# A change to a kernel

A Trainium2 kernel in raw Bass. Each change is traced through the code before it is run; then its result is given, and at the end why.

## The inputs

From the reference program:

~~~python
kernel_name = 'mk_gnn_preln_d4_gnn_r8_1c03f0'
~~~

The reference program's inputs, by name, type and shape:

~~~text
x: float32 [12500, 64]
src: int32 [200000]
dst: int32 [200000]
edge_attr_32: float32 [200000, 32]
edge_type_16: int32 [200000]
L0_gnn_weight: float32 [16, 64, 64]
L0_gnn_h_bias: float32 [64]
L0_gnn_loop_weight: float32 [64, 64]
L1_gnn_W: float32 [64, 128]
L1_gnn_b: float32 [64]
L2_gnn_W1: float32 [160, 128]
L2_gnn_b1: float32 [128]
L2_gnn_W2: float32 [128, 64]
L2_gnn_b2: float32 [64]
L2_gnn_Wn: float32 [64, 64]
L2_gnn_bn: float32 [64]
L3_gnn_u: float32 [256, 64]
L3_gnn_W1: float32 [96, 128]
L3_gnn_b1: float32 [128]
L3_gnn_W2: float32 [192, 64]
L3_gnn_b2: float32 [64]
~~~

## The kernel

This version passes the check below. Parts that the changes do not touch are left out, as marked.

~~~python
from contextlib import ExitStack
import concourse.bass as bass
from concourse import mybir
F32 = mybir.dt.float32
BF16 = mybir.dt.bfloat16
I32 = mybir.dt.int32
ALU = mybir.AluOpType
ACT = mybir.ActivationFunctionType
AX = mybir.AxisListType
DVE_ENGINE = mybir.EngineType.DVE
SP_ENGINE = mybir.EngineType.SP
ACT_ENGINE = mybir.EngineType.Activation
PE_ENGINE = mybir.EngineType.PE
P = 128
# ... lines 15 to 25 left out
ACC_W = NPAD + P
PAIRS = NB // 2
TILES = 4
GE = P * TILES
PER = 8
SLOTS = 4
ITERS = -(-E // (GE * PER))
G = ITERS * PER
CH = -(-G // P)
# ... lines 35 to 62 left out
DENSE_EDGES = DENSE_1 * GE
TAIL_EDGES = (DENSE_3 - DENSE_1) * GE
DENSE_CH = -(-DENSE_3 // P)
HI = NPAD // P
CUTS = 2
HALF_ROWS = 50
UNIT_COLS = 10
WIDEST = 7
STRIP_COLS = 128
HOT_END = HI * WIDEST
HOT_W = HOT_END + (2 * HALF_ROWS - HI) * WIDEST
ROW_STEP = 16
SRC_BITS = 14
SPARE_ROWS = 32
GAP = SPARE_ROWS * ROW_STEP
TABLE_ROWS = (DENSE_EDGES + GAP + TAIL_EDGES) // ROW_STEP + SPARE_ROWS
PACKED = (TABLE_ROWS - 1) * ROW_STEP + P
NO_NODE = 1 << 16
# ... lines 81 to 86 stand in the diff
    for n, (cols, shapes) in enumerate(PANEL_STRIPS + TAIL_STRIPS):
        if n == len(PANEL_STRIPS):
            node, gap = TAIL_NODE, -tile % P
        panels.append((cols, len(shapes), node, at))
        for shape in shapes:
            begin, col = len(frames), 0
            for width, tiles, count in shape:
                assert width <= WIDEST
                if runs and runs[-1][1:3] == (width, tiles) and n != len(PANEL_STRIPS):
                    runs[-1] = runs[-1][:3] + (runs[-1][3] + count, runs[-1][4])
                else:
                    runs.append((node, width, tiles, count, tile + gap))
                for _ in range(count):
                    frames.append((width, tiles, col, tile))
                    col, node, tile = col + width, node + width, tile + tiles
            assert col == cols <= STRIP_COLS
# ... lines 103 to 122 left out
TILE_WIDTH = [width for width, tiles, _, _ in FRAMES for _ in range(tiles)]
UNIT_TILES = [held[-1][3] + held[-1][1] for _, held in UNITS]
QUADS = [range(t, min(t + TILES, HEAD_TILES)) for t in range(0, HEAD_TILES, TILES)]
QUADS += [range(t, min(t + TILES, COUNT_TILES)) for t in range(HEAD_TILES, COUNT_TILES, TILES)]
QUAD_OF = [k for k, tiles in enumerate(QUADS) for _ in tiles]
LIST_CH = -(-LISTED // P)
# ... lines 129 to 131 left out
SPANS = ((29, 8), (72, 16), (116, 24), (164, 32), (201, 40), (242, 48), (290, 56), (335, 64), (380, 72), (384, 80),
         (G, P))
def span_of(group):
    return next(span for end, span in SPANS if group < end)
assert NB % 2 == 0 and GE == 512 and DENSE_1 % PER == 0 and DENSE_3 % PER == 0
def gnn_program(nc, x, src, dst, edge_attr, edge_type, w_rel, b_rel, w_loop, w_sum, b_sum,
# ... lines 138 to 147 left out
    list_table = nc.dram_tensor("list_table", [TABLE_ROWS, P], I32).ap()
    with ExitStack() as ctx:
        def sb(name, shape, dt=F32, scope=ctx):
            return scope.enter_context(nc.sbuf_tensor(name, shape, dt))
# ... lines 152 to 160 left out
        acc = sb("acc", [P, ACC_W])
        rel_dst = sb("rel_dst", [P, (G + PER) * TILES])
        idx_src = sb("idx_src", [P, (G + PER) * TILES], I32)
        base_row = sb("base_row", [1, CH * P], I32)
        ordered_row = sb("ordered_row", [1, CH * P], I32)
# ... lines 166 to 189 left out
        idx_rel = sb("idx_rel", [P, (G + PER) * TILES], I32, layer0)
        low_key = sb("low_key", [P, LIST_CH * P], BF16, layer0)
        frame_key = sb("frame_key", [P, LIST_CH * P], F32, layer0)
# ... lines 193 to 196 left out
        early_room = sb("early_room", [P, HALF_ROWS * STRIP_COLS], F32, layer0)
        early_x = early_room[:, 0:EARLY * TILES * D].rearrange("p (g u f) -> p g u f", g=EARLY, u=TILES)
        rel_key = sb("rel_key", [P, EARLY * TILES], F32, layer0)
        early_row = sb("early_row", [1, EARLY], I32, layer0)
        table_stored = nc.alloc_semaphore(name="table_stored")
        lists_in = nc.alloc_semaphore(name="lists_in")
        early_in = nc.alloc_semaphore(name="early_in")
# ... lines 204 to 209 left out
        env = locals()
# ... lines 211 to 220 left out
def setup(nc, sem, env):
# ... lines 222 to 226 left out
    w_edge, acc, base_row, passes = env["w_edge"], env["acc"], env["base_row"], env["passes"]
# ... lines 228 to 236 left out
    span_summed = sem("setup_span_summed")
    lists_ready = sem("setup_lists_ready")
    rows_made = sem("setup_rows_made")
    pack_ready = sem("setup_pack_ready")
    packed_stored = sem("setup_packed_stored")
    firsts_ready = sem("setup_firsts_ready")
    search_ready = sem("setup_search_ready")
    rows_turned = sem("setup_rows_turned")
    ready_made = sem("setup_ready_made")
    turned = sem("setup_turned")
    evacuated = sem("setup_evacuated")
    schedule_made = sem("setup_schedule_made")
    with ExitStack() as scope:
        def sb(name, shape, dt=F32):
            return scope.enter_context(nc.sbuf_tensor(name, shape, dt))
# ... lines 252 to 259 stand in the diff
        typ_f = sb("typ_f", [P, 1, GE])
        late = sb("late", [P, 1])
        first = sb("first", [P, CH])
        base_f = sb("base_f", [P, CH])
        in_span = sb("in_span", [P, 2])
        all_in = sb("all_in", [P, 1])
        low_end, high_end = ACC_W - DENSE_CH * GE - 3 * LIST_CH * P, ACC_W - DENSE_CH * GE
        packed_i = acc[:, high_end:ACC_W].bitcast(I32).rearrange("p (c e) -> p c e", c=DENSE_CH)
        pad_i = sb("pad_i", [1, PACKED - DENSE_EDGES - GAP - TAIL_EDGES], I32)
        tile_rows = acc[0:1, low_end:high_end].rearrange("a (t c) -> a t c", t=3)
        first_wide = acc[:, 0:DENSE_CH * P].rearrange("p (c m) -> p c m", c=DENSE_CH)
        tile_cols = acc[0:3 * LIST_CH, DENSE_CH * P:(DENSE_CH + 1) * P]
        group_of = sb("group_of", [P, CH])
        span = sb("span", [P, CH])
        lowest = sb("lowest", [P, CH])
        last_f = sb("last_f", [P, 1])
        ones = sb("ones", [P, P])
        part = sb("part", [P, 1])
        w_sum_raw = sb("w_sum_raw", [D, 2 * D])
        w0 = sb("w0", [P, D + RELS * D])
# ... lines 280 to 285 stand in the diff
        sum_ps = scope.enter_context(nc.psum_tensor("sum_ps", [P, 512], F32))
        w_ps = scope.enter_context(nc.psum_tensor("w_ps", [P, 512], F32))
        search_ps = scope.enter_context(nc.psum_tensor("search_ps", [P, 512], F32))
        full_rows = E // (P * GE) * P * GE
        tail_rows = (E - full_rows) // GE
        tail_edges = E - full_rows - tail_rows * GE
        full_windows = N // P
        tail_nodes = N - full_windows * P
        idx_src, idx_rel, rel_dst = env["idx_src"], env["idx_rel"], env["rel_dst"]
        count_iota, control, ordered, masked = (env["count_iota"], env["control"], env["ordered"],
                                                env["masked"])
        list_cols = env["list_cols"]
        packed, list_table = env["packed"], env["list_table"]
        table_stored, first_row = env["table_stored"], env["first_row"]
        passes_f, ordered_row, spare = env["passes_f"], env["ordered_row"], env["spare"]
        fast = ordered[0]
        rel_key, early_row = env["rel_key"], env["early_row"]
        lists = ([(idx_src, src_f, c) for c in range(CH)] + [(idx_rel, row_f, c) for c in range(CH)]
                 + [(rel_dst, off_f, c) for c in range(CH)] + [(rel_key, key_f, 0)])
        with nc.Block() as block:
            @block.gpsimd
            def _(pool):
                nc.gpsimd.memset(raw_dst[:, CH - 1, :], int(PAD_DST)).then_inc(zeroed, 1)
                nc.gpsimd.memset(raw_src[:, CH - 1, :], 0).then_inc(zeroed, 1)
                nc.gpsimd.memset(raw_typ[:, CH - 1, :], 0).then_inc(zeroed, 1)
# ... lines 311 to 324 left out
                nc.gpsimd.iota(group_of[:, :], [[P, CH]], base=0, channel_multiplier=1,
                               allow_small_or_imprecise_dtypes=True).then_inc(const_ready, 1)
                nc.gpsimd.iota(count_iota[:, :], [[1, HI * WIDEST]], base=0, channel_multiplier=0,
                               allow_small_or_imprecise_dtypes=True).then_inc(const_ready, 1)
                nc.gpsimd.memset(pad_i[:, :], NO_NODE << SRC_BITS).then_inc(rows_made, 1)
                for unused in (slice(HEAD_TILES, HEAD_CH * P), slice(LISTED, LIST_CH * P)):
                    nc.gpsimd.memset(tile_rows[:, 0, unused], float(NPAD)).then_inc(rows_made, 1)
                    nc.gpsimd.memset(tile_rows[:, 1:3, unused], 0.0).then_inc(rows_made, 1)
                for node, width, tiles, count, tile in RUNS:
                    to = slice(tile, tile + tiles * count)
                    nc.gpsimd.iota(tile_rows[:, 0, to].rearrange("a (f t) -> a f t", t=tiles),
                                   [[width, count], [0, tiles]], base=node, channel_multiplier=0,
                                   allow_small_or_imprecise_dtypes=True).then_inc(rows_made, 1)
                    nc.gpsimd.memset(tile_rows[:, 1, to], float(width)).then_inc(rows_made, 1)
                    if tiles == 1:
                        nc.gpsimd.memset(tile_rows[:, 2, to], 0.0).then_inc(rows_made, 1)
                    else:
# ... lines 342 to 347 stand in the diff
                for raw, edges in edge_lists:
                    sp.dma_start(raw[:, 0:CH - 1, :],
                                 edges[0:full_rows].rearrange("(c g e) -> g c e", g=P, e=GE)
                                 ).then_inc(edges_loaded, 16)
                sp.wait_ge(zeroed, 3)
                for raw, edges in edge_lists:
                    sp.dma_start(raw[0:tail_rows, CH - 1, :],
                                 edges[full_rows:full_rows + tail_rows * GE].rearrange("(g e) -> g e", e=GE)
                                 ).then_inc(edges_loaded, 16)
                    sp.dma_start(raw[tail_rows:tail_rows + 1, CH - 1, 0:tail_edges],
                                 edges[E - tail_edges:E].rearrange("(a e) -> a e", a=1)
                                 ).then_inc(edges_loaded, 16)
                sp.wait_ge(zeroed, 7)
                loads = []
                bias = lambda b: b.rearrange("(a f) -> a f", a=1)
# ... lines 363 to 394 left out
                whole = (DENSE_CH - 1) * P
                sp.dma_start(packed[0:whole * GE].rearrange("(c g e) -> g c e", g=P, e=GE),
                             packed_i[:, 0:DENSE_CH - 1, :]).then_inc(packed_stored, 16)
                sp.dma_start(packed[whole * GE:DENSE_EDGES].rearrange("(g e) -> g e", e=GE),
                             packed_i[0:DENSE_1 - whole, DENSE_CH - 1, :]).then_inc(packed_stored, 16)
# ... lines 400 to 402 left out
                sp.dma_start(packed[tail:tail + TAIL_EDGES].rearrange("(g e) -> g e", e=GE),
                             packed_i[DENSE_1 - whole:DENSE_3 - whole, DENSE_CH - 1, :]).then_inc(packed_stored, 16)
# ... lines 405 to 407 left out
                sp.dma_start(list_table, bass.AP(packed.tensor, 0, [[ROW_STEP, TABLE_ROWS], [1, P]])
                             ).then_inc(table_stored, 16)
                assert len(loads) == LOADS
# ... lines 411 to 413 left out
            def _(dve):
# ... lines 415 to 432 left out
                for (end, nodes), (_, more) in zip(SPANS[:-2], SPANS[1:-1]):
                    assert more - nodes == SPANS[0][1]
# ... lines 435 to 441 left out
                link(nc.vector.tensor_scalar(packed_i[:, :, :], raw_dst[:, 0:DENSE_CH, :], SRC_BITS, None,
                                             ALU.logical_shift_left))
                link(nc.vector.tensor_tensor(packed_i[:, :, :], packed_i[:, :, :], raw_src[:, 0:DENSE_CH, :],
                                             ALU.bitwise_or))
                dve.sem_inc(pack_ready, 1)
                dve.wait_ge(dst_ready, 1)
                link(nc.vector.tensor_scalar(base_f[:, :], dst_f[:, :, 0], 0.0, float(N - 1), ALU.is_lt,
                                             ALU.mult))
                link(nc.vector.scalar_tensor_tensor(out=first[:, :], in0=dst_f[:, :, 0], scalar=0.0,
                                                    in1=base_f[:, :], op0=ALU.max, op1=ALU.add))
                link(nc.vector.tensor_copy(first_wide[:, :, :],
                                           first[:, 0:DENSE_CH].unsqueeze(2).to_broadcast([P, DENSE_CH, P])))
                dve.sem_inc(firsts_ready, 1)
                def spread(t):
                    return t[:, :].unsqueeze(2).to_broadcast([P, CH, GE])
                link(nc.vector.tensor_tensor(off_f[:, :, :], dst_f[:, :, :], spread(first), ALU.subtract))
                dve.wait_ge(lists_ready, 3)
# ... lines 459 to 464 stand in the diff
                link(nc.vector.tensor_reduce(in_span[:, 0:1], inside[:, :, :], AX.XY, ALU.add))
                link(nc.vector.tensor_tensor(lowest[:, :], first[:, :], lowest[:, :], ALU.is_lt))
                link(nc.vector.tensor_scalar(late[:, :], group_of[:, 0:1], float(EARLY), None, ALU.is_lt))
                link(nc.vector.scalar_tensor_tensor(out=late[:, :], in0=first[:, 0:1],
                                                    scalar=float(EARLY_NODES - P // RELS), in1=late[:, :],
                                                    op0=ALU.is_gt, op1=ALU.mult))
                link(nc.vector.tensor_tensor(lowest[:, 0:1], lowest[:, 0:1], late[:, :], ALU.max))
                link(nc.vector.tensor_reduce(in_span[:, 1:2], lowest[:, :], AX.X, ALU.max))
                dve.sem_inc(span_ready, 1)
                dve.wait_ge(span_summed, 1)
                link(nc.vector.tensor_scalar(all_in[:, :], sum_ps[:, 0:1], float(E), None, ALU.is_equal))
                link(nc.vector.scalar_tensor_tensor(out=fast[:, :], in0=sum_ps[:, 1:2], scalar=0.0,
                                                    in1=all_in[:, :], op0=ALU.is_equal, op1=ALU.mult))
                link(nc.vector.tensor_scalar(spare[:, :], fast[:, :], float(-NPAD), float(NPAD), ALU.mult,
                                             ALU.add))
                link(nc.vector.tensor_scalar(passes_f[:, :], fast[0:1, :], float(1 - MAX_PASSES),
# ... lines 481 to 483 left out
                link(nc.vector.tensor_copy(base_wide[:, :, :],
                                           base_f[:, :].unsqueeze(2).to_broadcast([P, CH, NB])))
                nc.vector.tensor_tensor(off_f[:, :, :], dst_f[:, :, :], spread(base_f),
                                        ALU.subtract).then_inc(lists_ready, 1)
                dve.wait_ge(lists_ready, 5)
                nc.vector.scalar_tensor_tensor(out=key_f[:, :, :], in0=off_f[:, 0:1, :], scalar=float(RELS),
                                               in1=typ_f[:, :, :], op0=ALU.mult,
                                               op1=ALU.add).then_inc(lists_ready, 1)
# ... lines 492 to 499 left out
                link(nc.vector.tensor_copy(list_cols[:, :, :],
                                           search_ps[:, DENSE_CH * P:DENSE_CH * P + 3 * LIST_CH].rearrange(
                                               "p (t c) -> p t c", t=3)))
                link(nc.vector.tensor_copy(first_row[:, :], search_ps[:, 0:DENSE_3]))
                dve.wait_ge(turned, len(lists) + 1)
                link(nc.vector.tensor_copy(base_row[:, :], row_ps[0:1, 0:CH * P]))
                nc.vector.tensor_scalar(ordered_row[:, :], row_ps[0:1, 0:CH * P], spare[0:1, 0:1], None, ALU.add)
                nc.vector.memset(base_row[:, G:G + PER], P)
                nc.vector.tensor_scalar(early_row[:, :], row_ps[0:1, 0:EARLY], float(RELS),
                                        float((EARLY_NODES - P // RELS) * RELS), ALU.mult, ALU.min)
                link(nc.vector.scalar_tensor_tensor(out=iteration[:, :], in0=row_ps[0:NB, 0:G],
# ... lines 511 to 513 left out
                dve.wait_ge(turned, len(lists) + 3)
# ... lines 515 to 519 left out
                dve.wait_ge(turned, len(lists) + 4)
# ... lines 521 to 524 left out
            def _(pe):
                pe.wait_ge(chain, 1)
                def turn_rows():
                    pe.wait_ge(rows_turned, 16)
                    nc.tensor.transpose(search_ps[:, DENSE_CH * P:DENSE_CH * P + 3 * LIST_CH], tile_cols,
                                        ident[0:3 * LIST_CH, 0:3 * LIST_CH])
                    pe.wait_ge(firsts_ready, 1)
                    for c in range(DENSE_CH):
# ... lines 533 to 535 left out
                for n, (to, laid, c) in enumerate(lists):
                    if n >= 4:
                        pe.wait_ge(evacuated, n - 3)
                    if c == 0:
                        if to is idx_src:
                            pe.wait_ge(lists_ready, 1)
                        if to is idx_rel:
                            pe.wait_ge(lists_ready, 4)
                        if to is rel_key:
                            pe.wait_ge(lists_ready, 6)
                        if to is rel_dst:
# ... lines 547 to 549 left out
                            pe.wait_ge(lists_ready, 5)
# ... lines 551 to 553 left out
                    last.then_inc(turned, 1)
                turn_rows()
                for c in range(CH):
                    last = nc.tensor.matmul(row_ps[0:NB, c * P:(c + 1) * P], base_wide[:, c, :], ident[:, :],
                                            start=True, stop=True)
                last.then_inc(turned, 1)
                pe.wait_ge(loaded, 16 * LOADS)
                for half in range(2):
                    nc.tensor.transpose(w_ps[0:D, half * D:(half + 1) * D],
                                        w_sum_raw[:, half * D:(half + 1) * D],
                                        ident[0:D, 0:D]).then_inc(turned, 1)
                pe.wait_ge(ready_made, 1)
                nc.tensor.matmul(sum_ps[0:1, 64:64 + NB], ready[:, :], ident[0:NB, 0:NB], start=True,
                                 stop=True).then_inc(turned, 1)
            @block.scalar
            def _(act):
                act.wait_ge(edges_loaded, 9 * 16)
                nc.scalar.copy(dst_f[:, :, :], raw_dst[:, :, :]).then_inc(dst_ready, 1)
                nc.scalar.copy(src_f[:, :, :], raw_src[:, :, :]).then_inc(lists_ready, 1)
                nc.scalar.copy(row_f[:, :, :], raw_typ[:, :, :]).then_inc(lists_ready, 1)
                nc.scalar.copy(typ_f[:, :, :], raw_typ[:, 0:1, :]).then_inc(lists_ready, 1)
                for n, (to, _, c) in enumerate(lists):
                    act.wait_ge(turned, n + 1)
                    turned_lists = turn_ps[n % 4][:, :].rearrange("p (u g) -> p u g", u=TILES)
                    groups = EARLY if to is rel_key else min(P, G - c * P)
                    if c == 0 and to is not rel_key:
                        nc.scalar.activation(
                            to[:, G * TILES:(G + PER) * TILES].rearrange("p (g u) -> p u g", u=TILES),
                            turned_lists[:, :, 0:PER], ACT.Copy,
                            bias=float(-P) if to is rel_dst else 0.0)
# ... lines 584 to 589 stand in the diff
                                 ALU.add))
    link(nc.vector.tensor_copy(control["last"][:, :], last_f[0:1, :]))
    link(nc.vector.tensor_scalar(control["last_block"][:, :], ordered[0:1, :], float(1 - NB), float(NB),
                                 ALU.mult, ALU.add))
    link(nc.vector.tensor_scalar(control["outs"][:, :], ordered[0:1, :], float(1 - NB), float(NB - 1),
                                 ALU.mult, ALU.add))
    link(nc.vector.tensor_scalar(control["first"][:, :], ordered[0:1, :], float(ITERS - 1), None, ALU.mult))
    link(nc.vector.tensor_scalar(control["first_block"][:, :], ordered[0:1, :], float(NB - 1), None, ALU.mult))
    link(nc.vector.tensor_tensor(control["runs"][:, :], last_f[0:1, :], passes_f[:, :], ALU.mult))
    link(nc.vector.tensor_scalar(control["schedule"][:, :], schedule[:, :], last_f[0:1, 0:1], None, ALU.min))
def first_nodes(nc, sem, xs, w0_parts, table, ident, env):
    step = sem("first_step")
    var_ready = sem("first_var_ready")
    std_ready = sem("first_std_ready")
    h_ready = sem("first_h_ready")
    turn_begun = sem("first_turn_begun")
    turned = sem("first_turned")
    high_ready = sem("first_high_ready")
    low_ready = sem("first_low_ready")
    own_ready = sem("first_own_ready")
    own_added = sem("first_own_added")
    rows_ready = sem("first_rows_ready")
    rows_copied = sem("first_rows_copied")
    stored = [sem(f"first_stored{k}") for k in range(KW)]
    search_step = sem("first_search_step")
    groups_found = sem("first_groups_found")
    places_found = sem("first_places_found")
    acc, dst, list_table = env["acc"], env["dst"], env["list_table"]
# ... lines 618 to 627 stand in the diff
        def sb(n, shape, dt=F32):
            return scope.enter_context(nc.sbuf_tensor("first_" + n, shape, dt))
        def ps(n, shape):
            return scope.enter_context(nc.psum_tensor("first_" + n, shape, F32))
        mean = sb("mean", [P, KW])
        rstd = sb("rstd", [P, KW])
        xc = sb("xc", [P, KW, D])
        sq = sb("sq", [P, KW, D])
        h = [sb(f"h{i}", [P, KW, D]) for i in range(2)]
        ht = [sb(f"ht{i}", [P, BLK], F16) for i in range(2)]
        rows = [sb(f"rows{k}", [P, RELS * D]) for k in range(KW)]
        group_i = sb("group_i", [P, LIST_CH], I32)
        below = acc[:, 0:HEAD_CH * DENSE_1].rearrange("p (c g) -> p c g", c=HEAD_CH)
        tail_below = acc[:, HEAD_CH * DENSE_1:HEAD_CH * DENSE_1 + (LIST_CH - HEAD_CH) * (DENSE_3 - DENSE_1)].rearrange(
            "p (c g) -> p c g", c=LIST_CH - HEAD_CH)
        place_f = sb("place_f", [P, LIST_CH])
        place_i = sb("place_i", [P, LIST_CH], I32)
        group_rows = acc[:, 0:LIST_CH * GE].bitcast(I32).rearrange("p (c e) -> p c e", c=LIST_CH)
        room = acc[:, LIST_CH * GE:(LIST_CH + SEARCH) * GE].rearrange("p (c e) -> p c e", c=SEARCH)
# ... lines 647 to 649 left out
        with nc.Block() as block:
            @block.tensor
            def _(pe):
                pe.sem_inc(turned, 2)
                pe.sem_inc(own_ready, 1)
                pe.sem_inc(rows_ready, 2 * KW)
                def turn(b, s):
# ... lines 657 to 661 left out
                    last.then_inc(turned, 1)
# ... lines 663 to 689 left out
            def _(act):
# ... lines 691 to 694 left out
                def first_part(b, s):
                    act.wait_ge(rows_ready, (b + 1) * KW)
                    act.wait_ge(turned, b + 3)
# ... lines 698 to 701 left out
                        if k == 1 and more:
                            root(b + 1)
                        if k == 3 and more:
                            first_part(b + 1, 1 - s)
                        slot = (s * KW + k) % 2
                        act.wait_ge(rows_ready, b * KW + k + 1 + 2 * KW)
                        act.wait_ge(stored[k], 16 * b + 16)
                        nc.scalar.copy(rows[k][:, :], row_ps[slot][:, :]).then_inc(rows_copied, 1)
                root(0)
                first_part(0, 0)
                with act.Fori(0, PAIRS - 1) as q:
                    for s in range(2):
                        copy_rows(q * 2 + s, s, True)
                copy_rows(NB - 2, 0, True)
                copy_rows(NB - 1, 1, False)
# ... lines 717 to 729 stand in the diff
                    nc.gpsimd.indirect_dma_start(
# ... lines 731 to 737 stand in the diff
                    nc.gpsimd.indirect_dma_start(
                        lists[:, c, :], None, list_table,
                        bass.IndirectOffsetOnAxis(ap=place_i[:, c:c + 1], axis=0)).then_inc(lists_in, 16)
            @block.vector
            def _(dve):
                dve.sem_inc(own_added, 1)
                dve.sem_inc(low_ready, 1)
                def linker(at):
                    done = [0]
                    def link(ins):
                        done[0] += 1
                        ins.then_inc(step, 1)
                        dve.wait_ge(step, at + done[0])
                    return link
                def normalise(b, s, at):
                    xb = xs[:, bass.ds(b, 1), :].rearrange("p a (k f) -> p (a k) f", k=KW)
# ... lines 754 to 758 left out
                    dve.wait_ge(turned, b + 1)
# ... lines 760 to 770 left out
                def add_own(b):
                    xb = xs[:, bass.ds(b, 1), :].rearrange("p a f -> p (a f)")
# ... lines 773 to 797 left out
                def search(of):
                    at = slice(of[0], of[-1] + 1)
                    dve.wait_ge(groups_in[of[0] // SEARCH], 16 * len(of))
                    found(nc.vector.tensor_tensor(
                        room[:, 0:len(of), :], group_rows[:, at, :],
                        list_cols[:, 0, at].unsqueeze(2).to_broadcast([P, len(of), GE]), ALU.is_lt))
                    found(nc.vector.tensor_reduce(place_f[:, at], room[:, 0:len(of), :], AX.X, ALU.add))
                def find_places():
                    found(nc.vector.scalar_tensor_tensor(out=place_f[:, :], in0=list_group[:, :],
                                                         scalar=float(GE), in1=place_f[:, :], op0=ALU.mult,
                                                         op1=ALU.add))
                    found(nc.vector.tensor_scalar(place_f[:, HEAD_CH:LIST_CH], place_f[:, HEAD_CH:LIST_CH], float(GAP),
                                                  None, ALU.add))
                    found(nc.vector.tensor_copy(place_i[:, :], place_f[:, :]))
                    found(nc.vector.tensor_scalar(place_i[:, :], place_i[:, :], ROW_STEP.bit_length() - 1, None,
                                                  ALU.logical_shift_right))
                    nc.vector.tensor_tensor(place_i[:, :], place_i[:, :], list_cols[:, 2, :],
                                            ALU.add).then_inc(places_found, 1)
                normalise(0, 0, 0)
                split(0, 0, NORM_STEPS)
                normalise(1, 1, STEPS)
                begin = STEPS + NORM_STEPS
                for b in range(NB - 2):
                    s = b % 2
                    split(b + 1, 1 - s, begin + b * STEPS)
                    add_own(b)
# ... lines 824 to 832 stand in the diff
                add_own(NB - 1)
            @block.sync
            def _(sp):
                to = table.rearrange("(b k p r) f -> b k p (r f)", p=P, k=KW, r=RELS)
                for k in range(KW):
                    sp.sem_inc(stored[k], 16)
                with sp.Fori(0, NB) as b:
                    for k in range(KW):
                        sp.wait_ge(rows_copied, b * KW + k + 3)
                        sp.dma_start(to[bass.ds(b, 1), k].rearrange("a p f -> (a p) f"),
                                     rows[k][:, :]).then_inc(stored[k], 16)
                for k in range(KW):
                    sp.wait_ge(stored[k], 16 * NB + 16)
def norm_steps(nc, link, xb, mean, var, xc, sq):
    link(nc.vector.tensor_reduce(mean, xb, AX.X, ALU.add))
    link(nc.vector.tensor_scalar(mean, mean, 1.0 / D, None, ALU.mult))
# ... lines 849 to 853 left out
def layer_phase(nc, sem, layer, env):
# ... lines 855 to 861 left out
    acc = env["acc"]
    table, next_table = env["tables"][layer], env["tables"][nxt]
    pair_table, next_pair = env["pair_tables"][layer], env["pair_tables"][nxt]
    idx = env["idx_rel"] if layer == 0 else env["idx_src"]
# ... lines 866 to 871 left out
    low_key, frame_key, count_iota = env["low_key"], env["frame_key"], env["count_iota"]
# ... lines 873 to 876 left out
    DENSE = {1: DENSE_1, 3: DENSE_3}.get(layer, 0)
    FIRST = EARLY // PER if build else DENSE // PER
# ... lines 879 to 882 left out
    SEQUENCE = SEQUENCES.get(layer, [])
# ... lines 884 to 914 left out
    if mlp:
# ... lines 916 to 922 left out
        assert at <= STEPS
# ... lines 924 to 950 left out
    if build:
# ... lines 952 to 959 left out
        evacuated = sem(name + "evacuated")
# ... lines 961 to 1000 left out
    turned = sem(name + "turned")
# ... lines 1002 to 1009 left out
    with ExitStack() as scope:
        def sb(n, shape, dt=F32):
            return scope.enter_context(nc.sbuf_tensor(name + n, shape, dt))
        def ps(n, shape=(P, 512), dt=F32):
            return scope.enter_context(nc.psum_tensor(name + n, list(shape), dt))
        next_acc = acc
        if mlp:
            acc = sb("hidden_acc", [P, ACC_W])
# ... lines 1018 to 1064 left out
        if build:
# ... lines 1066 to 1072 left out
            strip = [env["early_room"][:, j * strip_bytes // 4:(j + 1) * strip_bytes // 4].bitcast(F8)
# ... lines 1074 to 1085 left out
            CHUNK_EVERY, BEGIN, END = 2, EARLY + 14, NG - 4
            CHUNK_FROM = EARLY + 3
            early_x, rel_key, early_row = env["early_x"], env["rel_key"], env["early_row"]
# ... lines 1089 to 1091 left out
            assert ends[-1] <= HOT * hot_words
# ... lines 1093 to 1105 left out
            assert EARLY % PER == 0 and P // RELS == SPANS[0][1] and EARLY <= SPANS[0][0]
            assert EARLY + 4 < min(first_step.values())
            chunk_at = {CHUNK_FROM + CHUNK_EVERY * m: m for m in range(len(CHUNKS))}
            assert max(chunk_at) < BEGIN
            weight = [sum(tiles * (3 * width + 11) for width, tiles, _, _ in held) +
# ... lines 1111 to 1118 left out
            assert u == len(UNITS)
# ... lines 1120 to 1143 left out
        def load_bases(engine_type, p, group, count=PER, highest=N - 1):
            _, values = nc.values_load_multi_w_load_instructions(
                env["base_row"][0:1, bass.ds(group, count)], engines=[engine_type], min_val=0, max_val=N - 1)
# ... lines 1147 to 1149 left out
        def load_ordered(engine_type, group):
            _, values = nc.values_load_multi_w_load_instructions(
                env["ordered_row"][0:1, bass.ds(group, PER)], engines=[engine_type], min_val=0, max_val=NPAD,
                skip_runtime_bounds_check_because="the table holds nodes, or the spare columns behind them")
            return values
        def run(eng, engine_type, edges, nodes, each_pass=None):
# ... lines 1156 to 1160 left out
            with eng.Fori(0, n_passes) as p:
                with eng.Fori(0, last_block) as b:
                    _, (lo, hi) = nc.values_load_multi_w_load_instructions(
                        schedule[0:1, bass.ds(b, 2)], engines=[engine_type], min_val=0, max_val=ITERS)
# ... lines 1165 to 1175 left out
        with nc.Block() as block:
            @block.gpsimd
            def _(pool):
                of = table[0] if mlp else table
                def gather_group(q):
                    g, group = q % PER, FIRST * PER + q
                    padding = group * GE >= E
                    pool.wait_ge(summed, q + SLOT_PER)
                    for u in range(1 if padding else TILES):
                        at = group * TILES + u
                        nc.gpsimd.indirect_dma_start(
                            msg[g][:, u, 0:2 * D if dense else width], None, of,
                            bass.IndirectOffsetOnAxis(ap=idx[:, at:at + 1], axis=0),
                        ).then_inc(gathered[g], 16 * TILES if padding else 16)
                def gather_slot(n, r, g):
# ... lines 1191 to 1193 left out
                    for u in range(TILES):
                        nc.gpsimd.indirect_dma_start(
                            msg[g][:, u, 0:2 * D if dense else width], None, of,
                            bass.IndirectOffsetOnAxis(ap=idx_slot[g][:, u:u + 1], axis=0),
# ... lines 1198 to 1206 left out
            def _(sp):
                full = E // GE
                tail_parts = (E - full * GE) // TILES
                groups = edge_attr[0:full * GE, :].rearrange("(g p u) f -> g p (u f)", p=P, u=TILES)
                def load_idx(i, g):
                    sp.dma_start(idx_slot[g][:, :],
                                 idx[:, bass.ds((i * PER + g) * TILES, TILES)]).then_inc(idx_in[g], 16)
                def load_attr(n, i, g, base):
                    j = g % SLOTS
                    sp.wait_ge(flipped if mlp else attr_ready, n * PER + g + 1)
                    if (ITERS - 1) * PER + g < full:
                        at = nc.s_assert_within(i * PER + g, min_val=0, max_val=full - 1,
                                                skip_runtime_bounds_check_because="i is below ITERS")
                        sp.dma_start(attr[j][:, :],
                                     groups[bass.ds(at, 1)].rearrange("a p f -> (a p) f")
                                     ).then_inc(attr_in[g], 16)
                    else:
                        sp.sem_inc(branch_begun, 1)
                        with sp.If(i < ITERS - 1):
# ... lines 1226 to 1228 left out
                            sp.dma_start(attr[j][:, :],
                                         groups[bass.ds(safe, 1)].rearrange("a p f -> (a p) f")
                                         ).then_inc(attr_in[g], 16)
                        with sp.Else():
                            if (ITERS - 1) * PER + g == full:
                                sp.dma_start(attr[j][0:tail_parts, :],
                                             edge_attr[full * GE:E, :].rearrange("(p u) f -> p (u f)",
# ... lines 1236 to 1239 left out
                    if mlp:
                        sp.wait_ge(pre_ready, n * PER + g + 1)
                        sp.dma_start(rcv[j][:, :],
                                     table[1][bass.ds(base, P), :]).then_inc(rcv_in[g], 16)
                def load_attr_group(q):
# ... lines 1245 to 1247 left out
                    if group == full:
                        sp.dma_start(attr[j][0:tail_parts, :],
                                     edge_attr[full * GE:E, :].rearrange("(p u) f -> p (u f)", u=TILES)
# ... lines 1251 to 1253 left out
                def load_rcv_group(q, base):
                    sp.wait_ge(pre_ready, q + 1)
                    sp.dma_start(rcv[q % SLOTS][:, :], table[1][bass.ds(base, P), :]
                                 ).then_inc(rcv_in[q % PER], 16)
                def store_strip(k):
                    cols, at, _, _ = STRIPS[k]
                    sp.wait_ge(evacuated, STRIP_UNITS[k])
# ... lines 1261 to 1296 left out
                if build:
# ... lines 1298 to 1303 left out
                    for q in range(NG):
                        if q + 2 < EARLY:
# ... lines 1306 to 1310 left out
                        for k in stored_at.get(q, []):
# ... lines 1312 to 1360 left out
            def _(act):
# ... lines 1362 to 1402 left out
                def take_keys(m):
# ... lines 1404 to 1409 left out
                    nc.scalar.copy(frame_key[:, at], unit_ps[m % 2][:, 512:512 + len(of) * P]).then_inc(keys_out, 1)
                def evacuate(u):
# ... lines 1412 to 1422 left out
                    nc.scalar.copy(to[:, :, col:col + w].rearrange("p (v h) c -> p v h c", v=2),
                                   of.rearrange("p v (h c) -> p v h c", c=w), saturate=False).then_inc(evacuated, 1)
# ... lines 1425 to 1433 left out
                def node_part(part, b, m):
                    if part == 0:
                        act.wait_ge(block_final, m + 1)
                        at = bass.ds(b * BLK, BLK)
                        nc.scalar.copy(stage[0:stage_rows, :], acc[0:stage_rows, at]).then_inc(staged, 1)
                    if part == 1 and final:
# ... lines 1440 to 1445 left out
                        with act.If(b < NB - 1):
                            safe = nc.s_assert_within(b, min_val=0, max_val=NB - 2,
                                                      skip_runtime_bounds_check_because="it is tested")
                            act.dma_start(out_blocks[bass.ds(safe, 1)].rearrange("a p k f -> (a p) k f"),
                                          xs[:, bass.ds(safe, 1), :].rearrange("p a (k f) -> p (a k) f", k=KW)
# ... lines 1451 to 1460 left out
                    if part in (6, 8):
                        t = (part - 6) // 2
                        w0, cols = halves[t][0] * P, len(halves[t]) * P
                        act.wait_ge(turned, m * 2 + t + 1)
                        nc.scalar.copy(ht[0:D, w0:w0 + cols], ht_ps[0:D, 0:cols]).then_inc(ht_ready, 1)
                    if part == 8 and paired:
                        act.wait_ge(pair_high, m + 1)
                        act.wait_ge(pair_low, m + 1)
                        act.dma_start(next_pair[bass.ds(b, 1)].rearrange("a p c -> (a p) c"),
                                      pair_of(m)[:, :, :, :].rearrange("p k t f -> p (k t f)")).then_inc(stored, 16)
                        to = next_table.rearrange("(b k p) f -> b p k f", p=P, k=KW)
                        act.dma_start(to[bass.ds(b, 1)].rearrange("a p k f -> (a p) k f"),
                                      pair_of(m)[:, :, :, :].rearrange("p k t f -> p k (t f)")).then_inc(stored, 16)
                    if part == 9 and nxt == 2:
# ... lines 1475 to 1481 left out
                        for t in range(2):
                            to = next_table[t][0:NPAD, :].rearrange("(b k p) f -> b p k f", p=P, k=KW)
                            act.dma_start(to[bass.ds(b, 1)].rearrange("a p k f -> (a p) k f"),
# ... lines 1485 to 1509 left out
                if build:
                    place_attr(0, 0)
                    for q in range(NG):
                        if q + 1 < NG:
                            place_attr((q + 1) // PER, (q + 1) % PER)
                        if q < EARLY:
# ... lines 1516 to 1551 left out
            def _(dve):
# ... lines 1553 to 1576 left out
                else:
                    nc.vector.memset(acc[0:sums, :], 0.0).then_inc(cleared, 1)
# ... lines 1579 to 1583 left out
                def select(n, i, g, span=P):
                    j = g % SLOTS
                    dve.wait_ge(summed, n * PER + g + SLOT)
                    rel = rel_dst[:, bass.ds((i * PER + g) * TILES, TILES)]
# ... lines 1588 to 1598 left out
                def add_sums(n, g, base, span=P):
                    dve.wait_ge(summed, n * PER + g + DONE)
                    dve.wait_ge(acc_added, n * PER + g + 2)
                    to = acc[0:sums, bass.ds(base, span)]
# ... lines 1603 to 1624 left out
                def make_early(e):
# ... lines 1626 to 1630 left out
                    if e == 0:
                        dve.wait_ge(env["early_in"], 16 * EARLY * TILES)
                    norm_steps(nc, link, early_x[:, e, :, :], early_mean[:, :], early_rstd[:, :], early_xc, early_sq)
# ... lines 1634 to 1652 left out
                def add_early(e, base):
# ... lines 1654 to 1656 left out
                    to = by_rel[:, :, :].rearrange("p n r -> p (n r)")[:, bass.ds(base, P)]
                    nc.vector.tensor_tensor(to, to, early_ps[e % 2], ALU.add).then_inc(early_added, 1)
                def finish_early(groups_added):
                    dve.wait_ge(early_added, EARLY)
# ... lines 1661 to 1665 left out
                    for rows, more in ((slice(D, DEG + 1), early_rest[D:DEG + 1, :]), (slice(0, D), early_out_ps)):
                        to = acc[rows, 0:EARLY_NODES]
# ... lines 1668 to 1672 left out
                def unpack(m):
# ... lines 1674 to 1684 left out
                    raw = frame_key[:, of[0] * P:(of[-1] + 1) * P].bitcast(I32).rearrange("p (c e) -> p c e", c=n)
                    hi, lo, node = [room_of(m, t, I32)[:, 0:n, :] for t in range(3)]
                    rel, inside, key = [room_of(m, t, F32)[:, 0:n, :] for t in range(3, 6)]
# ... lines 1688 to 1694 left out
                    link(nc.vector.tensor_tensor(inside, rel, column(1), ALU.is_lt))
                    link(nc.vector.tensor_tensor(key, key, rel, ALU.add))
                    link(nc.vector.scalar_tensor_tensor(out=inside, in0=rel, scalar=0.0, in1=inside,
                                                        op0=ALU.is_ge, op1=ALU.mult))
                    link(nc.vector.tensor_reduce(cover[:, m:m + 1], inside, AX.XY, ALU.add))
                    link(nc.vector.scalar_tensor_tensor(out=low, in0=lo, scalar=1.0, in1=inside, op0=ALU.add,
                                                        op1=ALU.mult))
                    dve.sem_inc(unpacked, 1)
                def make_hots(k):
                    tiles = QUADS[k]
                    at = tiles[0] + (LIST_GAP if tiles[0] >= HEAD_TILES else 0)
# ... lines 1706 to 1713 left out
                    for u, t in enumerate(tiles):
                        width = TILE_WIDTH[t]
                        last = nc.vector.tensor_scalar(frame_hot[k % HOT][:, u, HOT_END - HI * width:HOT_END],
                                                       count_iota[:, 0:HI * width], frame_key[:, at + u:at + u + 1],
# ... lines 1718 to 1735 left out
                def certify(k):
                    cols = STRIPS[k][0]
                    dve.wait_ge(evacuated, STRIP_UNITS[k])
# ... lines 1739 to 1752 left out
                def combine(k):
                    cols, held, node, _ = PANELS[SEQUENCE[k]]
                    w = cols * held
                    to = acc[0:D, node:node + w]
# ... lines 1757 to 1781 left out
                def node_part(part, b, m):
                    xb = xs[:, bass.ds(b, 1), :].rearrange("p a (k f) -> p (a k) f", k=KW)
                    done = [{4: steps - 2, 10: steps - 1}.get(part, 0)]
# ... lines 1785 to 1796 left out
                    if part == 2:
                        if nxt == 2:
                            dve.wait_ge(rows_copied, m * KW + 2)
                            link(nc.vector.tensor_scalar(ht[DEG:DEG + 1, :],
                                                         acc[DEG:DEG + 1, bass.ds(b * BLK, BLK)],
# ... lines 1802 to 1804 left out
                        share_b = share[:, bass.ds(b, 1), :].rearrange("p a k -> p (a k)").unsqueeze(2)
# ... lines 1806 to 1862 left out
                def control_later():
# ... lines 1864 to 1867 left out
                    control_link(nc.vector.scalar_tensor_tensor(out=later[:, :], in0=cover_ps,
                                                                scalar=float(DENSE_3 * GE), in1=later[:, :],
# ... lines 1870 to 1899 left out
                if build:
                    unpacks, checks, certs = [0], [0], [0]
                    select_group(0)
                    for q in range(NG):
# ... lines 1904 to 1907 left out
                        if q < EARLY:
# ... lines 1909 to 1911 left out
                        if 0 < q <= EARLY:
                            add_early(q - 1, early_bases[(q - 1) % PER])
                        if q < EARLY and q % PER == 0:
                            early_bases = next_early
                        if q == EARLY + 2:
# ... lines 1917 to 1971 left out
            def _(pe):
# ... lines 1973 to 2034 left out
                def weigh_early():
                    pe.wait_ge(early_added, EARLY)
# ... lines 2037 to 2051 left out
                def count_unit(u):
# ... lines 2053 to 2056 left out
                    if u >= 2:
                        pe.wait_ge(evacuated, u - 1)
                    to = unit_ps[u % 2][:, :].rearrange("p (v c) -> p v c", v=2)[:, :, 0:HALF_ROWS * w]
                    to = to.rearrange("p v (h c) -> p v h c", c=w)
                    for width, tiles, col, tile in held:
                        at = col - held[0][2]
                        for t in range(tile, tile + tiles):
# ... lines 2064 to 2069 left out
                            for half in range(2):
                                last = nc.tensor.matmul(
# ... lines 2072 to 2074 left out
                                    start=t == tile, stop=t == tile + tiles - 1)
# ... lines 2076 to 2107 left out
                def node_part(part, b, m):
# ... lines 2109 to 2118 left out
                    if part in (5, 7):
# ... lines 2120 to 2126 left out
                        last.then_inc(turned, 1)
# ... lines 2128 to 2167 left out
                if build:
                    for q in range(LAST_STEP):
                        if q < NG:
                            sum_up(q // PER, q % PER, span_of(FIRST * PER + q))
                            if q < EARLY:
                                sum_early(q)
                            if q == EARLY + 1:
# ... lines 2175 to 2189 left out
                if build:
                    pe.wait_ge(control_step, 5)
                    pe.wait_ge(evacuated, len(UNITS))
# ... lines 2193 to 2214 left out
~~~

## The check

Each version is built for the chip and then run in the instruction-level simulator with its race detector on. The run must end, and the outputs must be finite and agree with the reference within bounds. A version can fail by a data race, a semaphore race, a deadlock, NaN or inf, wrong values, a read of memory that it has not written, or a refusal by the build. The simulator fills memory that was never written with NaN and refuses most reads of bytes that still belong to an earlier tile. The race detector takes semaphore waits and drains, with what follows from them, as order. Queue order serves between TensorE's matmuls and transposes, except in the row-tile case below; on another engine it does not order a compute instruction's write after an earlier compute instruction's read, whatever the distance. It also counts as data races, when nothing orders them, two engines on one PSUM bank and 32-partition quadrant, reads included; two matmuls from different row tiles of one tiling mode into one bank and quadrant; and two Pool instructions in which different Q7 cores both read or both write the same 16 partitions, the cores being counted from each operand's start partition. A wait on an engine's compute instruction covers its earlier compute instructions. Most reads of SBUF or PSUM bytes last written under another tensor's name are refused, padding included.

## Change 1, to the kernel above

~~~diff
--- before.py
+++ after.py
@@ -81,6 +81,7 @@
 BLOCK_ENDS = (107, 151, 184, 212, 237, 259, 279, 298, 316, 333, 349, 364, 379)
 COUNT_MAX = 15.5
 EARLY, EARLY_NODES = 24, 64
+SETUP_TILES = 14
 HIGH = 4096.0
 def lay_out():
     panels, strips, frames, runs, node, tile, at, gap = [], [], [], [], 0, 0, 0, 0
@@ -252,8 +253,7 @@
         raw_dst = sb("raw_dst", [P, CH, GE], I32)
         raw_src = sb("raw_src", [P, CH, GE], I32)
         raw_typ = sb("raw_typ", [P, CH, GE], I32)
-        dst_f, src_f, inside = [env["early_room"][:, t * CH * GE:(t + 1) * CH * GE].rearrange("p (c e) -> p c e", c=CH)
-                                for t in range(3)]
+        dst_f = env["frame_key"][:, 0:CH * GE].rearrange("p (c e) -> p c e", c=CH)
         row_f = sb("row_f", [P, CH, GE])
         off_f = sb("off_f", [P, CH, GE])
         key_f = sb("key_f", [P, 1, GE])
@@ -280,6 +280,8 @@
         base_wide = sb("base_wide", [P, CH, NB])
         block_end = sb("block_end", [P, 1])
         iteration = acc[0:NB, (DENSE_CH + 1) * P:(DENSE_CH + 1) * P + G]
+        src_f = inside = acc[:, (DENSE_CH + 1) * P + G:(DENSE_CH + 1) * P + G + CH * GE].rearrange("p (c e) -> p c e", c=CH)
+        assert (DENSE_CH + 1) * P + G + CH * GE <= low_end
         ready = sb("ready", [NB, 1])
         turn_ps = [scope.enter_context(nc.psum_tensor(f"turn_ps{i}", [P, 512], F32)) for i in range(4)]
         row_ps = scope.enter_context(nc.psum_tensor("row_ps", [P, 512], F32))
@@ -342,6 +344,8 @@
                         nc.gpsimd.iota(tile_rows[:, 2, to].rearrange("a (f t) -> a f t", t=tiles),
                                        [[0, count], [P // ROW_STEP, tiles]], base=0, channel_multiplier=0,
                                        allow_small_or_imprecise_dtypes=True).then_inc(rows_made, 1)
+                pool.wait_ge(evacuated, 1)
+                gather_x(nc, env, range(SETUP_TILES))
             @block.sync
             def _(sp):
                 edge_lists = ((raw_dst, dst), (raw_src, src), (raw_typ, edge_type))
@@ -459,6 +463,8 @@
                 nc.vector.scalar_tensor_tensor(out=row_f[:, :, :], in0=src_f[:, :, :], scalar=float(RELS),
                                                in1=row_f[:, :, :], op0=ALU.mult,
                                                op1=ALU.add).then_inc(lists_ready, 1)
+                dve.wait_ge(turned, CH)
+                dve.wait_ge(lists_ready, 4)
                 link(nc.vector.tensor_tensor(inside[:, :, :], off_f[:, :, :], spread(span), ALU.is_lt))
                 link(nc.vector.scalar_tensor_tensor(out=inside[:, :, :], in0=off_f[:, :, :], scalar=0.0,
                                                     in1=inside[:, :, :], op0=ALU.is_ge, op1=ALU.mult))
@@ -584,6 +590,11 @@
                     nc.scalar.copy(
                         to[:, c * GE:c * GE + groups * TILES].rearrange("p (g u) -> p u g", u=TILES),
                         turned_lists[:, :, 0:groups]).then_inc(evacuated, 1)
+def gather_x(nc, env, tiles):
+    for t in tiles:
+        nc.gpsimd.indirect_dma_start(
+            env["early_x"][:, t // TILES, t % TILES, :], None, env["x"],
+            bass.IndirectOffsetOnAxis(ap=env["idx_src"][:, t:t + 1], axis=0)).then_inc(env["early_in"], 16)
 def make_control(nc, link, control, ordered, masked, last_f, passes_f, schedule):
     link(nc.vector.tensor_scalar(masked[:, :], ordered[:, :], -1.0, 4.0e6, ALU.add, ALU.mult))
     link(nc.vector.tensor_scalar(last_f[:, :], ordered[:, :], float(1 - ITERS), float(ITERS), ALU.mult,
@@ -618,10 +629,11 @@
     list_cols, list_group, frame_key = env["list_cols"], env["list_group"], env["frame_key"]
     first_row = env["first_row"]
     table_stored, lists_in = env["table_stored"], env["lists_in"]
-    SEARCH, SEARCH_FROM = 3, 3
+    SEARCH = 3
     SEARCHES = [range(c, min(c + SEARCH, LIST_CH)) for c in range(0, LIST_CH, SEARCH)]
     groups_in = [sem(f"first_groups_in{i}") for i in range(len(SEARCHES))]
-    AHEAD = 28
+    AHEAD = 42
+    SEARCH_AT = {4: (0,), 5: (1,), 6: (2, 3), 7: (4,), 8: (5, 6)}
     STEPS = 9
     NORM_STEPS = 8
     with ExitStack() as scope:
@@ -717,13 +729,7 @@
             @block.gpsimd
             def _(pool):
                 lists = frame_key[:, :].bitcast(I32).rearrange("p (c e) -> p c e", c=LIST_CH)
-                x, idx_src, early_x = env["x"], env["idx_src"], env["early_x"]
-                def gather_x(tiles):
-                    for t in tiles:
-                        nc.gpsimd.indirect_dma_start(
-                            early_x[:, t // TILES, t % TILES, :], None, x,
-                            bass.IndirectOffsetOnAxis(ap=idx_src[:, t:t + 1], axis=0)).then_inc(env["early_in"], 16)
-                gather_x(range(AHEAD))
+                gather_x(nc, env, range(SETUP_TILES, AHEAD))
                 pool.wait_ge(groups_found, 1)
                 of = dst[0:E // GE * GE].rearrange("(g e) -> g e", e=GE)
                 for c in range(LIST_CH):
@@ -731,7 +737,7 @@
                         group_rows[:, c, :], None, of,
                         bass.IndirectOffsetOnAxis(ap=group_i[:, c:c + 1], axis=0)
                     ).then_inc(groups_in[c // SEARCH], 16)
-                gather_x(range(AHEAD, EARLY * TILES))
+                gather_x(nc, env, range(AHEAD, EARLY * TILES))
                 pool.wait_ge(places_found, 1)
                 pool.wait_ge(table_stored, 16)
                 for c in range(LIST_CH):
@@ -824,9 +830,9 @@
                     normalise(b + 2, s, begin + b * STEPS + STEPS - NORM_STEPS)
                     if b < 2:
                         find_groups(b)
-                    if SEARCH_FROM <= b < SEARCH_FROM + len(SEARCHES):
-                        search(SEARCHES[b - SEARCH_FROM])
-                    if b == SEARCH_FROM + len(SEARCHES):
+                    for n in SEARCH_AT.get(b, ()):
+                        search(SEARCHES[n])
+                    if b == 1 + max(SEARCH_AT):
                         find_places()
                 split(NB - 1, 1, begin + (NB - 2) * STEPS)
                 add_own(NB - 2)
~~~

### Trace

1. The diff, in order.
 - `SETUP_TILES = 14` is new.
 - `dst_f` moves from `early_room` into `frame_key[:, 0:CH * GE]`.
 - `src_f` and `inside` become one view in `acc`, with an assert against `low_end`.
 - Pool, in setup, waits for `evacuated` 1 and issues 14 gathers into `early_x`, incrementing `early_in`.
 - DVE, in setup, waits for `turned` CH and `lists_ready` 4 before writing `inside`.
 - `gather_x` becomes a module function.
 - `SEARCH_FROM` becomes the table `SEARCH_AT`, and `AHEAD` goes from 28 to 42.
 - The gathers in `first_nodes` become tiles 14 to 41 and 42 to 95.
 - `find_places` moves to `b == 1 + max(SEARCH_AT)`, which is 9.

2. Sizes. `SPANS` ends with groups up to 384 and then G. `BLOCK_ENDS` has 13 entries, up to 379. These suggest NB = 14, G = 392 and CH = 4. The two halves of KW windows and `HI <= 2 * HALF_ROWS = 100` fit KW = 7, HI = 98, NPAD = 12544 and ACC_W = 12672. The constants are left out, so these values are inferred. The room in `first_nodes` needs (LIST_CH + 3) * 512 <= 12672, so LIST_CH <= 21. Seven searches need LIST_CH from 19 to 21.

3. Does the new assert hold? DENSE_CH = 3 fits `DENSE_1 - whole` with whole = 256. The view starts at 4 * 128 + 392 = 904 and ends at 904 + 2048 = 2952. `low_end` is 12672 - 1536 - 384 * LIST_CH: 3840 for 19, 3456 for 20 and 3072 for 21. 2952 is below all three.

4. Does anything in setup overlap the new view in `acc`? `first_wide` holds columns 0 to 383, `tile_cols` 384 to 511 and `iteration` 512 to 903. `tile_rows` begins at `low_end`, and `packed_i` lies above it. The view holds 904 to 2951. All these names are views of `acc`, so no read crosses a tensor name. The printed lines show no other access to `acc` in setup.

5. Does `dst_f` fit `frame_key`, and is it free? It needs 2048 fp32 of LIST_CH * 128, which is at least 2432 for 19. ACT writes it before `dst_ready`, and DVE reads it after waiting for that. Its last printed reader is the second `off_f` subtraction, inside setup. `frame_key` is next written by the list gathers in `first_nodes`, which come after the setup block and after `places_found` and `table_stored`. `frame_key` is allocated in the layer0 scope, outside setup's own scope. No clash is found.

6. Can `inside` overwrite `src_f` while it is still needed? There are two readers: the PE transposes for lists 0 to 3, and the DVE op that makes `row_f`. Each list ends in `last.then_inc(turned, 1)`, and `turn_rows()` comes after the whole loop. So `turned` 4 means that lists 0, 1, 2 and 3, all on `src_f`, are done. For the DVE reader queue order would not serve. The increments of `lists_ready` are three by ACT, one by the `row_f` op, then `off_f` as the fifth and `key_f` as the sixth, both later on the same DVE queue. The value 4 therefore needs the `row_f` op complete. Both readers are covered, and so is ACT's write.

7. Could the new DVE wait form a cycle? PE reaches lists 0 to 3 after `chain` 1 and `lists_ready` 1, and `n >= 4` is the first list that waits for `evacuated`. `lists_ready` 1 comes from ACT's `src_f` copy. `chain` 1 precedes this point on DVE. None of the four lists needs `span_ready` or a later DVE step: the `rel_dst` branch, with its partly hidden lines, begins only at list 8. List 4 needs `lists_ready` 4, which DVE incremented before the new wait. There is no cycle.

8. Do the new waits upset counts on `chain`? Neither added wait increments anything, and `link` is not called more often. Absolute waits on `chain` keep their meaning.

9. Pool gathers in setup: are their offsets ready? The last ACT copy of list 0 writes `idx_src[:, 0:512]` and increments `evacuated`. The gathers read columns 0 to 13. The activation for c == 0 writes only columns from G * TILES = 1568 on. So `evacuated` 1 covers exactly the written offsets. That semaphore has one incrementing engine in the printed lines, ACT in list order, so no other increment can satisfy the wait. Pool's wait sits after all its iotas and memsets, so it delays none of them, and ACT and PE reach list 0 without anything behind it.

10. Are the destinations free? Tile 0 goes to `early_x[:, 0, 0, :]`, tile 7 to `[:, 1, 3, :]` and tile 13 to `[:, 3, 1, :]`. `early_room` formerly held `dst_f`, `src_f` and `inside`; all three have moved out, so no printed setup access touches it. Before the move such gathers would have collided; now they do not. `env["x"]`, `env["early_x"]` and `env["early_in"]` were all read from `env` by the removed lines. The operands are SBUF and DRAM, legal for a Pool indirect DMA.

11. What if gathers are still in flight when setup ends? `early_in` is allocated in the outer scope, not by the phase's `sem`. The totals are 14 + 28 + 54 = 96 = EARLY * TILES, and `make_early` waits for `16 * EARLY * TILES` = 1536. The wait is for the complete sum, so mixed partial DMA increments cannot meet it early. The Trainium skill's DMA page says only the full count means that all data landed, and this wait is of that kind. `idx_src`, the offset source, lies in outer scope too. Its only printed later writes, lists 1 to 3, start at columns 512, 1024 and 1536, clear of columns 0 to 13.

12. Search schedule. The trips are b = 4: search 0; b = 5: 1; b = 6: 2 and 3; b = 7: 4; b = 8: 5 and 6. At b = 6 search 3 rewrites `room` after search 2's reduce. The ops go through `found`, whose body is left out, but consecutive dependent ops inside one search already rely on it. The values fit the 7 searches of step 2. Each search waits for its own `groups_in`, 16 times its length, and those gathers need only `groups_found`, which follows b = 1. `find_places` at b = 9 comes after the last search and lies inside `range(NB - 2)`, since the old call stood at b = 3 + 7 = 10.

13. Does the larger AHEAD create a cycle? The 28 gathers before the wait for `groups_found` depend on no DVE work of this phase. They only delay the group gathers, and DVE waits for those by semaphore.

14. Weighing. The riskiest new access is `inside` written over `src_f`, closed by `dve.wait_ge(turned, CH)` together with `dve.wait_ge(lists_ready, 4)`. Next is the setup gather, closed by `pool.wait_ge(evacuated, 1)` and by moving all three views out of `early_room`. What remains uncertain is the inferred constants and the hidden setup lines. The forecast is that the version passes.

Verdict before the run: it passes the check (chance of passing: 86 in 100).

### Result

The version passed the check. It also gave the right result on a Trainium2 chip.

## Why change 1 passed

A near version was refused by the build:

~~~text
AssertionError: ran out of SBUF while allocating tensor off_f (dt.float32[128, 4, 512]); need 8192B, have 4800B (base=224544, top=229344)
  line 2217, in kernel: gnn_program(nc, *args, out)
  line 207, in gnn_program: setup(nc, sem, locals())
  line 259, in setup: off_f = sb("off_f", [P, CH, GE])
  line 252, in sb: return scope.enter_context(nc.sbuf_tensor(name, shape, dt))
~~~

From that version to this one:

~~~diff
--- before.py
+++ after.py
@@ -254,6 +254,5 @@
         raw_src = sb("raw_src", [P, CH, GE], I32)
         raw_typ = sb("raw_typ", [P, CH, GE], I32)
-        dst_f = sb("dst_f", [P, CH, GE])
-        src_f = sb("src_f", [P, CH, GE])
+        dst_f = env["frame_key"][:, 0:CH * GE].rearrange("p (c e) -> p c e", c=CH)
         row_f = sb("row_f", [P, CH, GE])
         off_f = sb("off_f", [P, CH, GE])
@@ -282,5 +281,5 @@
         block_end = sb("block_end", [P, 1])
         iteration = acc[0:NB, (DENSE_CH + 1) * P:(DENSE_CH + 1) * P + G]
-        inside = acc[:, (DENSE_CH + 1) * P + G:(DENSE_CH + 1) * P + G + CH * GE].rearrange("p (c e) -> p c e", c=CH)
+        src_f = inside = acc[:, (DENSE_CH + 1) * P + G:(DENSE_CH + 1) * P + G + CH * GE].rearrange("p (c e) -> p c e", c=CH)
         assert (DENSE_CH + 1) * P + G + CH * GE <= low_end
         ready = sb("ready", [NB, 1])
@@ -465,4 +464,6 @@
                                                in1=row_f[:, :, :], op0=ALU.mult,
                                                op1=ALU.add).then_inc(lists_ready, 1)
+                dve.wait_ge(turned, CH)
+                dve.wait_ge(lists_ready, 4)
                 link(nc.vector.tensor_tensor(inside[:, :, :], off_f[:, :, :], spread(span), ALU.is_lt))
                 link(nc.vector.scalar_tensor_tensor(out=inside[:, :, :], in0=off_f[:, :, :], scalar=0.0,
~~~

The easiest place to break is the reuse that saves the space. `dst_f` had to leave its old columns in `early_room`, because the 14 setup gathers now write the first 14 * D columns there, and `dst_f` held columns 0 to 2047. `src_f` moved too, although its columns, from 2048 on, lie clear of those gathers: 96 * D columns fit the 6400 of `early_room`, so 14 * D is below 934. The near version gave each its own tensor by `sb("dst_f", ...)` and `sb("src_f", ...)`, 4 × 512 × 4 = 8192 B per partition each. Its build stopped at `off_f`: 224544 + 4800 = 229344, which is 3392 B short. This version takes those 16384 B from memory already held: `dst_f` is `env["frame_key"][:, 0:CH * GE]`, and `src_f = inside` is one view of `acc`. Capacity decides the near case; that rule is in the message.

The shared view then needs its readers finished before `inside` is written. `dve.wait_ge(turned, CH)` covers the PE transposes of the four `src_f` lists. `dve.wait_ge(lists_ready, 4)` covers the DVE op that makes `row_f`, which queue order alone would not under the stated check. No run is shown of a version with the shared view but without those waits. The gathers themselves are held by `pool.wait_ge(evacuated, 1)`, after list 0 has filled `idx_src[:, 0:512]`, and by the full `early_in` count of 1536. The chip run also gave the right result.

The trace in hindsight. The forecast was right. Step 6 decided it: both readers of `src_f` are closed by the two waits. The message confirms CH = 4, inferred in step 2; NB, G, DENSE_CH and the range 19 to 21 for LIST_CH stay inferences from left-out lines, and steps 3, 4, 5 and 12 rest on them. Step 12 also rests on the unprinted body of `found`. Steps 4, 5 and 10 cover printed accesses only; the pass leaves no fault there that the check finds. The trace made no space sum; the near version shows that space was the tight point, and the build of this version settles that it fits.

To carry over. When a buffer is freed by moving its tenants, check that new tensors fit, and where two tenants share one view, find a completion wait or an explicit drain that orders the new write after every reader of the first, including one on the writer's own engine.
